# A change to a kernel

A Trainium2 kernel in raw Bass. Each change is traced through the code before it is run; then its result is given, and at the end why.

## The inputs

The reference program's inputs, by name, type and shape:

~~~text
L0_attn_a_x: float32 [4, 512, 256]
L0_attn_a_Wq: float32 [256, 1280]
L0_attn_a_Wdkv: float32 [256, 64]
L0_attn_a_Wkr: float32 [256, 64]
L0_attn_a_Wukv: float32 [64, 512]
L0_attn_a_Wo: float32 [256, 256]
L0_attn_b_residual: float32 [2, 256, 256]
L0_attn_b_W_in: float32 [256, 1344]
L0_attn_b_conv_w: float32 [768, 4]
L0_attn_b_conv_b: float32 [768]
L0_attn_b_A_log: float32 [64]
L0_attn_b_D: float32 [64]
L0_attn_b_dt_bias: float32 [64]
L0_attn_b_norm_w: float32 [512]
L0_attn_b_W_out: float32 [512, 256]
L0_attn_b_mup_vector: float32 [1344]
L0_ffn_W1: float32 [8, 256, 512]
L0_ffn_b1: float32 [8, 512]
L0_ffn_W2: float32 [8, 512, 512]
L0_ffn_b2: float32 [8, 512]
L0_ffn_W3: float32 [8, 512, 256]
L0_ffn_b3: float32 [8, 256]
L0_ffn_Wg: float32 [256, 8]
L0_ffn_bg: float32 [8]
~~~

## The kernel

This version passes the check below. Parts that the changes do not touch are left out, as marked.

~~~python
from contextlib import ExitStack
import numpy as np
import concourse.bass as bass
from concourse import mybir
F32 = mybir.dt.float32
F16 = mybir.dt.float16
BF16 = mybir.dt.bfloat16
I32 = mybir.dt.int32
ALU = mybir.AluOpType
ACT = mybir.ActivationFunctionType
AX = mybir.AxisListType
ds = bass.ds
P = 128
B, S, D = 4, 512, 256
NT = B * S // P
TB = S // P
KD = D // P
EPS = 1e-5
NH, DH, DR, LAT = 16, 16, 64, 64
HD = DH + DR
HALF = DR // 2
ATT_SCALE = float(HD) ** -0.5
NE, H1, TOPK = 8, 512, 2
ST = 2 * P
NSLOT = (B * S * TOPK + NE * (ST - 1)) // ST
# ... lines 26 to 32 stand in the diff
        self.nc, self.ctx, self.stage, self.sems = nc, ctx, stage, []
    def sb(self, name, shape, dt=F32):
        return self.ctx.enter_context(self.nc.sbuf_tensor(f"{self.stage}_{name}", shape, dt))
    def banks(self, n=8):
        return [self.ctx.enter_context(self.nc.psum_tensor(f"{self.stage}_bank{i}", [P, 512], F32)) for i in range(n)]
    def slab(self, name, size):
        self.sb(name + "_fit", [P, (-self.nc.sbuf_base) % 32 // 4 + 8])
        at = self.nc.sbuf_base + (-self.nc.sbuf_base) % 32
# ... lines 41 to 44 left out
    def sem(self, name):
        self.sems.append(self.ctx.enter_context(self.nc.semaphore(f"{self.stage}_{name}")))
        return self.sems[-1]
# ... lines 48 to 60 left out
def wait_alone(eng, sem, value, passed):
    eng.wait_ge(sem, value)
    eng.sem_inc(passed, 1)
class Chain:
    def __init__(self, eng, sem, passed=None):
        self.eng, self.sem, self.passed, self.base, self.n = eng, sem, passed, 0, 0
    def __call__(self, ins):
# ... lines 68 to 71 left out
        else:
            wait_alone(self.eng, self.sem, self.base + self.n, self.passed)
# ... lines 74 to 80 left out
class SplitWeights:
# ... lines 82 to 91 left out
    def scalar(self, act, g):
        for i in self.split_at(g):
            act.wait_ge(self.loaded[i], 16)
            act.activation(whole(self.parts[i][1]), whole(self.staged[i]), ACT.Copy).then_inc(self.high_ready, 1)
    def vector(self, dve, g):
        for i in self.split_at(g):
            dve.wait_ge(self.high_ready, i + 1)
            dve.tensor_tensor(whole(self.parts[i][2]), whole(self.staged[i]), whole(self.parts[i][1]),
                              ALU.subtract).then_inc(self.low_ready, 1)
    def gpsimd(self, pool):
        pass
def layer_norm_stage(nc, stage, X, XN, XTh, XTl, identf, make_alongside=None):
    G = NT // TB
    with ExitStack() as ctx:
# ... lines 106 to 113 left out
        bank = t.banks()
# ... lines 115 to 122 left out
        def _(dve):
            link = Chain(dve, ordered)
            for g in range(G + 1):
                if g < G:
                    for i in range(TB):
                        last = dve.bn_stats(stats[:, i, :], X[:, g * TB + i, :])
                    link(last)
                    for i in range(TB):
                        last = dve.bn_aggr(mv[:, i, :], stats[:, i, :])
# ... lines 132 to 142 left out
                if g:
                    for k in range(KD):
                        dve.wait_ge(high_ready, (g - 1) * KD + k + 1)
                        dve.tensor_tensor(XTl[:, k, tok(g - 1)], bank[(g - 1) % 2 * KD + k][:, :], XTh[:, k, tok(g - 1)],
                                          ALU.subtract).then_inc(low_ready, 1)
# ... lines 148 to 150 left out
        def _(act):
            for g in range(G + 1):
# ... lines 153 to 155 left out
                if g:
                    for k in range(KD):
                        act.wait_ge(xpose_ready, (g - 1) * KD + k + 1)
                        act.activation(XTh[:, k, tok(g - 1)], bank[(g - 1) % 2 * KD + k][:, :], ACT.Copy).then_inc(high_ready, 1)
# ... lines 160 to 179 left out
def constants_stage(nc, x, cos, sin, X, identf, identb, upper_neg, cosT, sinT):
    with ExitStack() as ctx:
# ... lines 182 to 185 left out
        def _(sp):
            sp.dma_start(X[:, :, :], x.rearrange("b (t p) d -> p (b t) d", p=P)).then_inc(loaded, 16)
            sp.dma_start(cosT[:, :], cos).then_inc(loaded, 16)
            sp.dma_start(sinT[:, :], sin).then_inc(loaded, 16)
            sp.wait_ge(loaded, 48)
        @block.gpsimd
        def _(pool):
            pool.memset(identf[:, :], 0.0).then_inc(cleared, 1)
            pool.memset(upper_neg[:, :], 0.0).then_inc(cleared, 1)
            pool.wait_ge(cleared, 2)
            pool.affine_select(out=identf[:, :], in_=identf[:, :], compare_op=ALU.not_equal, fill=1.0, base=0,
                               pattern=[[-1, P]], channel_multiplier=1).then_inc(made, 1)
            pool.affine_select(out=upper_neg[:, :], in_=upper_neg[:, :], compare_op=ALU.is_ge, fill=-1e30, base=0,
                               pattern=[[-1, P]], channel_multiplier=1).then_inc(made, 1)
# ... lines 200 to 217 stand in the diff
        pth, ptl = t.sb("pth", [P, 2, 10 * P], F16), t.sb("ptl", [P, 2, 10 * P], F16)
        nmax = t.sb("nmax", [P, 2, TB])
        rinv = t.sb("rinv", [P, TB])
# ... lines 221 to 228 stand in the diff
        first_drained, second_drained = sem("first_drained"), sem("second_drained")
        summed, rope_high, rope_low = sem("summed"), sem("rope_high"), sem("rope_low")
        moved = [sem(f"moved{i}") for i in range(2)]
        lat_high, qn_high, kn_high, v_high, oT_high = (sem(n) for n in ("lat_high", "qn_high", "kn_high", "v_high", "oT_high"))
        score_ready, max_ready, prob_ready = sem("score_ready"), sem("max_ready"), sem("prob_ready")
# ... lines 234 to 246 stand in the diff
                pr = g // 2 + 2
                return ("pair", pr) if pr < NPR else None
            name = {1: "oT", 3: "op", 5: "lat", 7: "qn", 9: "kn", 11: "kr", 13: "v"}.get(h)
            n = b - 1 if h < 5 else b + 1
            return (name, n) if name and 0 <= n < B else None
        done = START + [job_at(g) for g in range(NG) if job_at(g)] + [("oT", B - 1), ("op", B - 1)]
        nth = {job: n for n, job in enumerate(done)}
        nth_second = {job: n for n, job in enumerate(j for j in done if j[0] != "lat")}
        turn = {job: n for n, job in enumerate(j for j in done if j[0] in ("pair", "kr"))}
        def wait_drained(eng, job):
            eng.wait_ge(first_drained, nth[job] + 1)
# ... lines 258 to 322 stand in the diff
            def project(out, wh, wl, at, width, b):
                tok = slice(b * S, (b + 1) * S)
                for k in range(KD):
                    ins = product3(pe, out, (wh[:, k, at:at + width], wl[:, k, at:at + width]), (XTh[:, k, tok], XTl[:, k, tok]),
                                   k == 0, k == KD - 1)
                return ins
# ... lines 329 to 347 left out
            def wait_inputs(job):
                what, n = job
                if what in ("kn", "v"):
                    wait_drained(pe, ("lat", n))
                if what == "oT":
                    pe.wait_ge(out_copied, (n + 1) * NH)
# ... lines 354 to 379 left out
            def second_half(job):
# ... lines 381 to 390 left out
                elif what == "qn":
                    ins = project(bank[1][:, :], wxh, wxl, QN_AT + P, P, n)
                elif what == "kn":
                    ins = keys(1)
                elif what == "v":
                    ins = values(1)
                elif what == "oT":
                    ins = turn_output(n, 1)
                else:
# ... lines 400 to 417 stand in the diff
                at, n = chunks[c]
                pe.wait_ge(prob_ready, 3 * g + c + 1)
                if 3 * g + c >= 2:
                    pe.wait_ge(pT_low, 3 * g + c - 1)
                bk = bank[5 + (3 * g + c) % 2]
                for j in range(n // P):
                    ins = pe.transpose(bk[:, j * P:(j + 1) * P], prob[:, g % 2, at + j * P:at + (j + 1) * P], identf[:, :])
                ins.then_inc(pT_ready, 1)
            def weigh_values(g):
                b, h = divmod(g, NH)
# ... lines 428 to 466 left out
        def _(act):
# ... lines 468 to 475 left out
            def high_probs(g, c):
                at, n = chunks[c]
                act.wait_ge(pT_ready, 3 * g + c + 1)
                act.activation(pth[:, g % 2, at:at + n], bank[5 + (3 * g + c) % 2][:, 0:n], ACT.Copy).then_inc(pT_high, 1)
            def high_half(job, x):
                what, n = job
                if what not in ("lat", "qn", "kn", "v", "oT") or (what == "lat" and x):
                    return
                if x == 0:
# ... lines 485 to 496 stand in the diff
                else:
                    act.activation(oTh[:, x, :], bank[x][:, :], ACT.Copy).then_inc(oT_high, 1)
            def high_rope(job):
                what, n = job
                if what not in ("pair", "kr"):
                    return
                r = turn[job]
                act.wait_ge(summed, r + 1)
                if what == "kr":
                    ins = act.activation(KA[:, n % 2, :], rope[:, r % 2, :], ACT.Copy)
                else:
                    if n >= 2:
                        act.wait_ge(moved[n % 2], moved_by(n - 2))
# ... lines 510 to 517 left out
            for g in range(NG):
                job, last, more = job_at(g), job_at(g - 1) if g else None, g + 1 < NG
# ... lines 520 to 536 left out
        def _(dve):
            dve.memset(zeros[:, :], 0.0).then_inc(zeros_made, 1)
            dve.memset(vh[:, :, :, :, DH:DH + 1], 1.0).then_inc(ones_made, 1)
            dve.memset(vl[:, :, :, :, DH:DH + 1], 0.0).then_inc(ones_made, 1)
            def maxima(g, u):
                bk, tiles = units[u]
                dve.wait_ge(score_ready, 3 * g + u + 1)
# ... lines 544 to 547 left out
            def low_probs(g, c):
                at, n = chunks[c]
                dve.wait_ge(pT_high, 3 * g + c + 1)
                dve.tensor_tensor(ptl[:, g % 2, at:at + n], bank[5 + (3 * g + c) % 2][:, 0:n], pth[:, g % 2, at:at + n],
                                  ALU.subtract).then_inc(pT_low, 1)
# ... lines 553 to 555 left out
            def invert_sums(g):
                dve.wait_ge(out_ready, g + 1)
                dve.reciprocal(rinv[:, :].unsqueeze(2), outputs(g)[:, :, DH:DH + 1]).then_inc(inverted, 1)
            def normalise(g):
                b, h = divmod(g, NH)
                dve.wait_ge(inverted, g + 1)
                dve.tensor_tensor(O[:, b % 2, :, h * DH:(h + 1) * DH], outputs(g)[:, :, 0:DH],
                                  rinv[:, :].unsqueeze(2).broadcast_to([P, TB, DH]), ALU.mult).then_inc(out_copied, 1)
            def drain(job, x):
# ... lines 565 to 572 left out
                if what in ("pair", "kr"):
# ... lines 574 to 576 left out
                    to = turned[:, r % 2, x, :]
                    if what == "kr":
                        ins = dve.scalar_tensor_tensor(to, bank[x][:, :], ATT_SCALE, table[:, :], ALU.mult, ALU.mult)
                    else:
                        ins = dve.tensor_tensor(to, bank[x][:, :], table[:, :], ALU.mult)
                elif what == "op":
                    xt = X[:, n * TB + 2 * x:n * TB + 2 * x + 2, :].rearrange("p i d -> p (i d)")
                    ins = dve.tensor_tensor(xt, bank[x][:, :], xt, ALU.add)
                elif what == "lat":
                    dve.wait_ge(lat_high, n + 1)
# ... lines 587 to 596 stand in the diff
                    tiles = slice(2 * x, 2 * x + 2)
                    ins = dve.tensor_tensor(vl[:, n % 2, tiles, :, 0:DH], bank[x][:, :].rearrange("p (i h d) -> p i h d", i=2, d=DH),
                                            vh[:, n % 2, tiles, :, 0:DH], ALU.subtract)
                else:
                    dve.wait_ge(oT_high, 2 * n + x + 1)
                    ins = dve.tensor_tensor(oTl[:, x, :], bank[x][:, :], oTh[:, x, :], ALU.subtract)
                ins.then_inc(second_drained if x else first_drained, 1)
            for job in START:
# ... lines 605 to 608 left out
            for g in range(NG):
                job, last, more = job_at(g), job_at(g - 1) if g else None, g + 1 < NG
# ... lines 611 to 613 left out
                if last:
                    drain(last, 1)
# ... lines 616 to 633 left out
        def _(pool):
            def sum_rope(job):
# ... lines 636 to 639 left out
                wait_alone(pool, first_drained, nth[job] + 1, passed)
                wait_alone(pool, second_drained, nth_second[job] + 1, passed)
                if r >= 2:
                    wait_alone(pool, rope_high, r - 1, passed)
                pool.tensor_tensor(rope[:, r % 2, :], turned[:, r % 2, 0, :], turned[:, r % 2, 1, :], ALU.add).then_inc(summed, 1)
            def low_rope(job):
                what, n = job
                if what not in ("pair", "kr"):
                    return
# ... lines 649 to 666 stand in the diff
            for g in range(NG):
# ... lines 668 to 677 stand in the diff
    identf = c["identf"]
    with ExitStack() as ctx:
        t = Tensors(nc, ctx, stage)
        sb, sem = t.sb, t.sem
        W = sb("W", [P, NE * 2 * WCOLS], F16)
        b12, b3b = sb("b12", [P, 2, NE * KH]), sb("b3b", [P, NE, D])
        wg, bg = sb("wg", [P, KD, NE]), sb("bg", [P, NE])
        wgh, wgl = sb("wgh", [P, KD, NE], F16), sb("wgl", [P, KD, NE], F16)
# ... lines 686 to 693 left out
        XTh, XTl = (t.at(n, [P, 2, KD, S], F16, second + i * 2 * KD * S * 2) for i, n in enumerate(("XTh", "XTl")))
# ... lines 695 to 702 left out
        tile_start, before, ones = sb("tile_start", [P, NSLOT]), sb("before", [P, P], BF16), sb("ones", [P, P], BF16)
# ... lines 704 to 719 left out
        bank = t.banks()
        loaded, biases = sem("loaded"), sem("biases")
        weights = [sem(f"weights{e}") for e in range(NE)]
# ... lines 723 to 751 left out
        def _(sp):
            sp.dma_start(wg[:, :, :], ins["L0_ffn_Wg"].rearrange("(k p) n -> p k n", p=P)).then_inc(loaded, 16)
            sp.dma_start(bg[:, :], ins["L0_ffn_bg"].unsqueeze(0).broadcast_to([P, NE])).then_inc(loaded, 16)
            def expert(e):
                sp.dma_start(W[:, e * 2 * WCOLS:(e + 1) * 2 * WCOLS], split_w[e, :, :]).then_inc(weights[e], 16)
            expert(0)
            for g in range(G):
                sp.wait_ge(norm_dve, g + 1)
                sp.wait_ge(norm_act, g + 1)
                sp.dma_start(group_rows(xn_rows[1:, :], g), XN[:, g * TB:(g + 1) * TB, :]).then_inc(xn_stored, 16)
# ... lines 762 to 764 left out
            sp.dma_start(b3b[:, :, :], ins["L0_ffn_b3"].unsqueeze(0).broadcast_to([P, NE, D])).then_inc(biases, 16)
# ... lines 766 to 770 left out
            for e in range(NE):
                sp.wait_ge(weights[e], 16)
# ... lines 773 to 775 left out
            for g in range(G):
                for k in range(TOPK):
# ... lines 778 to 780 left out
                    sp.dma_start(back[:, i % 4, :, :], group_rows(y_rows[1 + k * B * S:, :], g)).then_inc(back_loaded[i % 4], 16)
        @block.gpsimd
        def _(pool):
# ... lines 784 to 788 left out
            pool.iota(expert_m8[:, :, :], [[0, NT], [1, NE]], base=-NE, **exact).then_inc(made, 1)
            pool.iota(tile_start[:, :], [[ST, NSLOT]], base=0, **exact).then_inc(made, 1)
            pool.iota(rows16[:, :], [[1, P]], base=0, **exact).then_inc(made, 1)
            pool.iota(spare_f[:, :], [[1, C]], base=1 + TOPK * B * S, **exact).then_inc(made, 1)
# ... lines 793 to 826 left out
        def _(pe):
            def turn(g):
# ... lines 829 to 854 left out
            pe.matmul(bank[6][:, 0:NT * NE], ones[:, :], flat, start=True, stop=True).then_inc(ranks_ready, 1)
            pe.matmul(bank[5][:, 0:NT * NE], before[:, :], flat, start=True, stop=True).then_inc(ranks_ready, 1)
# ... lines 857 to 893 left out
            def layer3(j):
# ... lines 895 to 897 left out
                for a in range(2):
                    for k in range(KH):
                        rows = slice(a * P, (a + 1) * P)
# ... lines 901 to 916 left out
        def _(act):
# ... lines 918 to 922 left out
            def copy_turned(g):
                if g >= 2:
                    act.wait_ge(logits_ready, g - 1)
                for k in range(KD):
                    act.wait_ge(xpose_ready, g * KD + k + 1)
                    act.activation(XTh[:, g % 2, k, :], bank[g % 2 * KD + k][:, :], ACT.Copy).then_inc(xt_high, 1)
            act.wait_ge(loaded, 32)
            act.activation(wgh[:, :, :], wg[:, :, :], ACT.Copy).then_inc(wg_high, 1)
# ... lines 931 to 950 left out
            def high_in(j):
                act.wait_ge(xT_ready, j + 1)
                act.activation(xTh[:, :, :].rearrange("p k n -> p (k n)"), bank[0][:, :], ACT.Copy).then_inc(xT_high, 1)
# ... lines 954 to 965 left out
            if out is not None:
                for g in range(G):
                    act.wait_ge(added, (g + 1) * TOPK * TB)
                    act.dma_start(group_rows(out.rearrange("b s d -> (b s) d"), g),
                                  X[:, g * TB:(g + 1) * TB, :]).then_inc(stored, 16)
                act.wait_ge(stored, 16 * G)
        @block.vector
        def _(dve):
# ... lines 974 to 992 left out
            def low_turned(g):
                if g >= 2:
                    dve.wait_ge(logits_ready, g - 1)
                for k in range(KD):
                    dve.wait_ge(xt_high, g * KD + k + 1)
                    dve.tensor_tensor(XTl[:, g % 2, k, :], bank[g % 2 * KD + k][:, :], XTh[:, g % 2, k, :],
                                      ALU.subtract).then_inc(xt_low, 1)
            statistics(0)
            dve.wait_ge(wg_high, 1)
            dve.tensor_tensor(wgl[:, :, :], wg[:, :, :], wgh[:, :, :], ALU.subtract).then_inc(wg_low, 1)
# ... lines 1003 to 1016 left out
            dve.tensor_tensor(logit[:, :, :], logit[:, :, :], wide(col[:, :]), ALU.subtract).then_inc(shifted, 1)
# ... lines 1018 to 1081 left out
            def split(layer, j):
                for u in range(2):
                    dve.wait_ge(gelu_ready[layer], 2 * j + u + 1)
                    half = slice(2 * u, 2 * u + 2)
# ... lines 1086 to 1117 left out
SH, SP_, SS, SK = 64, 8, 128, 4
SD = SH * SP_
CONV = SD + 2 * SS
CB = CONV // P
PROJ = SD + CONV + SH
XB = SD // P
LOG_TERMS = 8
UNSCALE = 2.0 ** -14
class SsmWeights:
    def __init__(self, t, ins, scratch, wih, wil, conv_w, conv_b, dt_bias, neg_a, d_col):
        self.ins, self.wih, self.wil, self.conv_w, self.conv_b = ins, wih, wil, conv_w, conv_b
# ... lines 1129 to 1134 left out
    def sync(self, sp):
        ins, loaded = self.ins, self.loaded
# ... lines 1137 to 1139 left out
        for half in range(2):
            rows = slice(half * SH, (half + 1) * SH)
# ... lines 1142 to 1203 left out
def ssm_project_stage(nc, XTh, XTl, weights, outs, identf):
    wih, wil, conv_w, conv_b, dt_bias, neg_a = weights[:-1]
    zs, skip, dtx, Bt, G, CT, FT, Etok, dec, piece = outs
# ... lines 1207 to 1210 left out
    with ExitStack() as ctx:
        t = Tensors(nc, ctx, "proj")
        sb, sem = t.sb, t.sem
# ... lines 1214 to 1225 left out
        bank = t.banks()
# ... lines 1227 to 1232 left out
        def _(pe):
# ... lines 1234 to 1291 left out
            def turn(rows, bks, chunks):
# ... lines 1293 to 1389 left out
        def _(dve):
# ... lines 1391 to 1427 left out
            def decays():
# ... lines 1429 to 1439 left out
                dve.tensor_tensor(flat(lo16), poly, flat(hi16), ALU.subtract).then_inc(s["lo_done"], 1)
# ... lines 1441 to 1452 left out
        def _(pool):
# ... lines 1454 to 1457 left out
            wait_alone(pool, s["da_done"], 1, s["passed"])
# ... lines 1459 to 1467 left out
            wait_alone(pool, s["turned"], 4 * PAIRS, s["passed"])
            with pool.Fori(0, NT) as n:
                wait_alone(pool, s["xt_done"], n + 3, s["passed"])
# ... lines 1471 to 1474 left out
        def _(sp):
            for part, (src, done) in enumerate(((hi16, "hi_done"), (lo16, "lo_done"))):
                sp.wait_ge(s[done], 1)
                for bb in range(2):
                    for r in range(PAIRS):
                        sp.dma_start(piece[part * SH:(part + 1) * SH, 2 * r + bb, :], src[bb * SH:(bb + 1) * SH, r, :]).then_inc(s["pieces"], 16)
            sp.wait_ge(s["pieces"], 4 * PAIRS * 16)
def ssm_heads_stage(nc, X, inputs, weights):
    zs, skip, dtx, Bt, G, CT, FT, Etok, dec, piece = inputs
    wo, identf4, one_hot, select, eps, windows = weights
    RING, WINDOWS, Q = 4, windows.shape[1], SH // TB
# ... lines 1486 to 1489 left out
    with ExitStack() as ctx:
        t = Tensors(nc, ctx, "ssm")
        sb, sem = t.sb, t.sem
# ... lines 1493 to 1500 left out
        bank = t.banks(4)
# ... lines 1502 to 1511 left out
        def mult_count(qn, j):
            heads, name = (dve_heads, "mult_dve") if j % Q in dve_heads else (pool_heads, "mult_pool")
# ... lines 1514 to 1531 left out
        def _(pe):
# ... lines 1533 to 1573 left out
            def quarter(b, q, finish):
                qn = b * TB + q
                first, last = is_static(q, 0), is_static(q, TB - 1)
                fb, fc, n = finished(b, q)
                for j in range(Q):
# ... lines 1579 to 1581 left out
                    if j == 0:
                        pe.wait_ge(s["y_read"], qn + 1)
                    pe.wait_ge(s["window_done"], b * SH + h + 1)
                    wait_alone(pe, *mult_count(qn, j), s["pe_passed"])
# ... lines 1586 to 1616 left out
        def _(act):
            def keep(fb, fc, n):
                act.wait_ge(s["decay_psum"], n + 1)
                act.activation(select_q[:, :], one(select, fb % 2 * XB + fc), ACT.Copy).then_inc(s["select_kept"], 1)
                act.wait_ge(s["inter_psum"], n + 1)
                act.wait_ge(s["state_done"], (fb + 1) * NS + 1)
                act.activation(Sq[:, :, :], states[:, :, ds(fc * P, P)], ACT.Copy).then_inc(s["state_kept"], 1)
            def keep_decay(n):
                act.wait_ge(s["decay_psum"], n + 2)
                act.wait_ge(s["inter_read"], n + 1)
                act.activation(decay[:, :], bank[2][:, P:], ACT.Copy).then_inc(s["decay_kept"], 1)
# ... lines 1628 to 1631 left out
            def root(b, n):
                act.wait_ge(s["ss_read"], n + 2)
                act.wait_ge(s["rstd_done"], b)
                act.activation(sd[:, :], ssum[:, :], ACT.Sqrt, scale=1.0 / SD, bias=eps[:, :]).then_inc(s["sd_done"], 1)
            def quarter(b, q, finish):
                first = is_static(q, 0)
                fb, fc, n = finished(b, q)
                for j in range(Q):
# ... lines 1640 to 1643 left out
                    act.activation(windows[:, j % WINDOWS, :, AT:AT + SP_], dtx[:, ds(b * TB, TB), ds(h * SP_, SP_)],
                                   ACT.Copy).then_inc(s["window_done"], 1)
                    if first and j in (1, 7, 10):
                        v = b * NS + (1, 7, 10).index(j)
                        act.wait_ge(s["upd_psum"], v + 1)
                        act.activation(Bq[:, :], one(Bt, v), ACT.Copy).then_inc(s["b_kept"], 1)
# ... lines 1650 to 1663 left out
        def _(dve):
# ... lines 1665 to 1673 left out
            def scan(b, q, j):
                dve.wait_ge(s["bc_ready"], b * SH + q * Q + j + 1)
# ... lines 1676 to 1680 left out
            def read_block(fb, fc, n, qn):
                dve.wait_ge(s["y_done"], qn * Q + RING)
# ... lines 1683 to 1706 left out
            def add_outputs(b, n):
# ... lines 1708 to 1713 left out
                for half in range(2):
                    dve.wait_ge(s["out_psum"], b * 2 - 1 + half)
# ... lines 1716 to 1721 left out
            def quarter(b, q, finish):
                qn = b * TB + q
                first, last = is_static(q, 0), is_static(q, TB - 1)
# ... lines 1725 to 1752 left out
        def _(pool):
            pool.sem_inc(s["mult_pool"], len(pool_heads))
            pool.sem_inc(s["mixed"], 1)
            def gate(fb, fc, n):
                wait_alone(pool, s["inter_read"], n + 2, s["passed"])
                wait_alone(pool, s["y_read"], n + 1 + TB, s["passed"])
                block_g = one(g, fc)
                pool.tensor_tensor(block_g[:, P:], block_g[:, P:], carried[:, :], ALU.add).then_inc(s["mixed"], 1)
                wait_alone(pool, s["mixed"], n + 2, s["passed"])
                pool.tensor_tensor(block_g, block_g, one(zs, fb * XB + fc), ALU.mult).then_inc(s["gated"], 1)
            def quarter(b, q, finish):
                qn = b * TB + q
                first = is_static(q, 0)
                fb, fc, n = finished(b, q)
                for j in range(Q):
                    if j in pool_heads:
                        gh = b * SH + q * Q + j
                        wait_alone(pool, s["scan_done"], gh + 3, s["passed"])
                        wait_alone(pool, s["y_done"], gh + 1, s["passed"])
                        pool.tensor_tensor(GL[:, j % RING, :, :], L[:, j % RING, :, :], G[:, ds(b * TB, TB), :],
                                           ALU.mult).then_inc(s["mult_pool"], 1)
                    if first and j in (0, 5, 8):
                        i = (0, 5, 8).index(j)
                        v = b * NS + i
                        wait_alone(pool, s["upd_psum"], v + 1, s["passed"])
# ... lines 1778 to 1784 left out
def ssm_layer(nc, ins, X, c):
    with ExitStack() as ctx:
# ... lines 1787 to 1790 left out
                  t.sb("piece", [2 * SH, B, S], F16))
        with ExitStack() as inner:
            t = Tensors(nc, inner, "ssmi")
            XTh, XTl = t.sb("XTh", [P, KD, B * S], F16), t.sb("XTl", [P, KD, B * S], F16)
            weights = (t.sb("wih", [P, KD, PROJ], F16), t.sb("wil", [P, KD, PROJ], F16), t.sb("conv_w", [P, CB, SK]),
                       t.sb("conv_b", [P, CB]), t.sb("dt_bias", [P, 1]), t.sb("neg_a", [P, 1]), t.sb("d_col", [P, XB]))
            scratch = inputs[0][:, 0:NT // 2, :].rearrange("p a n -> p (a n)")
            layer_norm_stage(nc, "ln2", X, None, XTh, XTl, c["identf"], lambda t: SsmWeights(t, ins, scratch, *weights))
            ssm_project_stage(nc, XTh, XTl, weights, inputs, c["identf"])
        t = Tensors(nc, ctx, "ssmh")
        weights = (t.sb("wo", [P, XB, D]), t.sb("identf4", [P, TB, P]), t.sb("one_hot", [P, SH], F16),
# ... lines 1802 to 1808 stand in the diff
        cosT, sinT = t.sb("cosT", [P, S]), t.sb("sinT", [P, S])
        constants_stage(nc, ins["x"], ins["cos"], ins["sin"], X, c["identf"], identb, upper_neg, cosT, sinT)
        pair = lambda name, shape: (t.sb(name + "h", shape, F16), t.sb(name + "l", shape, F16))
        XTh, XTl = pair("XT", [P, KD, B * S])
        wr, wt, wx = pair("wr", [P, KD, NH * DR]), pair("wt", [P, KD, NH * DR]), pair("wx", [P, KD, NH * DH + LAT + 4 * DR])
        wu, wo = pair("wu", [LAT, NH * 2 * DH]), pair("wo", [P, KD, D])
        rows = lambda a: a.rearrange("(k p) n -> p k n", p=P)
        parts = [
            (rows(ins["att_turned"][0]), *wr), (rows(ins["att_turned"][1]), *wt), (rows(ins["att_mixed"]), *wx),
# ... lines 1818 to 1824 stand in the diff
        X = t.sb("X", [P, NT, D])
        c = {"identf": t.sb("identf", [P, P])}
        split_w = nc.dram_tensor("split_w", [NE, P, 2 * WCOLS], F16, kind="Internal").ap()
        xn_rows = nc.dram_tensor("xn_rows", [1 + B * S, D], F32, kind="Internal").ap()
# ... lines 1829 to 1835 stand in the diff
def rope_tables():
    inv_freq = np.float32(1.0) / np.power(np.float32(10000.0), np.arange(0, DR, 2, dtype=np.float32) / np.float32(DR))
    freqs = np.arange(S, dtype=np.float32)[:, None] * inv_freq[None, :]
    cos, sin = np.cos(freqs).T, np.sin(freqs).T
    return np.concatenate([cos, cos] * 2), np.concatenate([-sin, sin] * 2)
_INS = ["L0_attn_a_Wo", "L0_attn_b_W_in",
        "L0_attn_b_conv_w", "L0_attn_b_conv_b", "L0_attn_b_A_log", "L0_attn_b_D", "L0_attn_b_dt_bias", "L0_attn_b_norm_w",
        "L0_attn_b_W_out", "L0_attn_b_mup_vector", "L0_ffn_b1", "L0_ffn_b2", "L0_ffn_b3", "L0_ffn_Wg", "L0_ffn_bg"]
def attention_weights(Wq, Wdkv, Wkr, Wukv):
    Wq, Wdkv, Wkr, Wukv = (np.asarray(w) for w in (Wq, Wdkv, Wkr, Wukv))
    q = Wq.reshape(D, NH, HD)
    rope, nope = q[:, :, DH:], q[:, :, :DH].reshape(D, NH * DH)
# ... lines 1848 to 1852 left out
def expert_pieces(W1, W2, W3):
    rows = lambda w: np.asarray(w).reshape(NE, -1, P, w.shape[2]).transpose(0, 2, 1, 3).reshape(NE, P, -1)
    one = np.concatenate([rows(W1), rows(W2), rows(W3)], axis=2)
    return one.reshape(NE, P, PIECES, PIECE).transpose(0, 2, 1, 3)
def kernel(**inputs):
# ... lines 1858 to 1865 left out
    for name, a in arrays.items():
        given[f"in_{name}"] = np.ascontiguousarray(a)
        placed[name] = nc.dram_tensor(f"in_{name}", given[f"in_{name}"].shape, mybir.dt.from_np(given[f"in_{name}"].dtype),
                                      kind="ExternalInput").ap()
# ... lines 1870 to 1873 left out
~~~

## The check

Each version is built for the chip and then run in the instruction-level simulator with its race detector on. The run must end, and the outputs must be finite and agree with the reference within bounds. A version can fail by a data race, a semaphore race, a deadlock, NaN or inf, wrong values, a read of memory that it has not written, or a refusal by the build. The simulator fills memory that was never written with NaN and refuses most reads of bytes that still belong to an earlier tile.

## Change 1, to the kernel above

~~~diff
--- before.py
+++ after.py
@@ -26,7 +26,7 @@
 KH = H1 // P
 W2_AT, W3_AT = KD * H1, KD * H1 + KH * H1
 WCOLS = W3_AT + KH * D
-PIECES = 8
+PIECES = 4
 PIECE = WCOLS // PIECES
 class Tensors:
     def __init__(self, nc, ctx, stage):
@@ -200,18 +200,18 @@
             pool.wait_ge(made, 2)
             pool.tensor_copy(identb[:, :], identf[:, :]).then_inc(made, 1)
             pool.wait_ge(made, 3)
-def attention_stage(nc, X, XTh, XTl, weights, identf, identb, upper_neg, cosT, sinT, ffn_w, split_w, xn_rows):
+def attention_stage(nc, X, XTh, XTl, weights, identf, identb, upper_neg, cosT, sinT, ffn_w, split_w, nope, xn_rows):
     (wrh, wrl), (wth, wtl), (wxh, wxl), (wuh, wul), (woh, wol) = weights
     QN_AT, LAT_AT, KR_AT, KT_AT = 0, NH * DH, NH * DH + LAT, NH * DH + LAT + P
     NG, NPR = B * NH, B * NH // 2
     QK = DR + 3 * DH
     with ExitStack() as ctx:
         t = Tensors(nc, ctx, "att")
-        QA, QB, KB = (t.sb(n, [P, 4, S], F16) for n in ("QA", "QB", "KB"))
+        Q, KB = t.sb("Q", [P, NH, 2, S], F16), t.sb("KB", [P, NH, S], F16)
         KA, krl = t.sb("KA", [P, 2, S], F16), t.sb("krl", [DR, S], F16)
         turned, rope = t.sb("turned", [P, 2, 2, S]), t.sb("rope", [P, 2, S])
         pair = t.sb("pair", [P, 2, 2, S], F16)
-        qnh, qnl, knh, knl = (t.sb(n, [P, 2, 2, S], F16) for n in ("qnh", "qnl", "knh", "knl"))
+        qnh, qnl, knh, knl = (t.sb(n, [P, 2, S], F16) for n in ("qnh", "qnl", "knh", "knl"))
         ckh, ckl = t.sb("ckh", [LAT, S], F16), t.sb("ckl", [LAT, S], F16)
         vh, vl = (t.sb(n, [P, 2, TB, NH, DH + 1], F16) for n in ("vh", "vl"))
         prob = t.sb("prob", [P, 2, 10 * P])
@@ -221,8 +221,7 @@
         O = t.sb("O", [P, 2, TB, D])
         oTh, oTl = t.sb("oTh", [P, KD, S], F16), t.sb("oTl", [P, KD, S], F16)
         zeros = t.sb("zeros", [1, D])
-        piece = t.sb("piece", [P, 3, PIECE])
-        piece_h, piece_l = t.sb("piece_h", [P, 3, PIECE], F16), t.sb("piece_l", [P, 3, PIECE], F16)
+        piece, halves = t.sb("piece", [P, 2, PIECE]), t.sb("halves", [P, 2, 2, PIECE], F16)
         bank = t.banks()
         sem = t.sem
         first_ready, second_ready = sem("first_ready"), sem("second_ready")
@@ -234,13 +233,14 @@
         pT_ready, pT_high, pT_low = sem("pT_ready"), sem("pT_high"), sem("pT_low")
         out_ready, inverted, out_copied = sem("out_ready"), sem("inverted"), sem("out_copied")
         passed, zeros_made, rows_cleared, ones_made = sem("passed"), sem("zeros_made"), sem("rows_cleared"), sem("ones_made")
-        piece_in, piece_out = [[sem(f"piece_{what}{i}") for i in range(3)] for what in ("in", "out")]
+        piece_in, piece_out = [[sem(f"piece_{what}{i}") for i in range(2)] for what in ("in", "out")]
+        nope_out, nope_in = sem("nope_out"), [sem(f"nope_in{i}") for i in range(2)]
         piece_high, piece_low = sem("piece_high"), sem("piece_low")
         block = t.block()
         units = [(2, [(3, 0)]), (3, [(2, 0)]), (4, [(1, 0), (0, 2 * P)])]
         p_at = {3: 0, 2: 4 * P, 1: 7 * P, 0: 9 * P}
         chunks = [(0, 4 * P), (4 * P, 3 * P), (7 * P, 3 * P)]
-        START = [("lat", 0), ("kr", 0), ("pair", 0), ("qn", 0), ("kn", 0), ("pair", 1), ("v", 0)]
+        START = [("qn", 0), ("lat", 0), ("kn", 0), ("kr", 0), ("pair", 0), ("pair", 1), ("v", 0)]
         def job_at(g):
             b, h = divmod(g, NH)
             if h % 2 == 0:
@@ -258,65 +258,89 @@
             if job in nth_second:
                 eng.wait_ge(second_drained, nth_second[job] + 1)
         def moved_by(pr):
-            b, p = divmod(pr, NH // 2)
-            return 16 * (b * 74 + (p // 2 + 1) * 18 + 2)
+            return 16 * 4 * (pr // 2 + 1)
+        HALF_IN = 16 * 7
         @block.sync
         def _(sp):
             sp.wait_ge(zeros_made, 1)
             sp.dma_start(xn_rows[0:1, :], zeros[:, :]).then_inc(rows_cleared, 16)
             def load(n):
                 e, q = divmod(n, PIECES)
-                sp.dma_start(piece[:, n % 3, :], ffn_w[e, q, :, :]).then_inc(piece_in[n % 3], 16)
+                sp.dma_start(piece[:, n % 2, :], ffn_w[e, q, :, :]).then_inc(piece_in[n % 2], 16)
             def store(n):
                 e, q = divmod(n, PIECES)
-                at = q * PIECE
-                sp.wait_ge(piece_high, n + 1)
-                sp.dma_start(split_w[e, :, at:at + PIECE], piece_h[:, n % 3, :]).then_inc(piece_out[n % 3], 16)
                 sp.wait_ge(piece_low, n + 1)
-                sp.dma_start(split_w[e, :, WCOLS + at:WCOLS + at + PIECE], piece_l[:, n % 3, :]).then_inc(piece_out[n % 3], 16)
+                sp.dma_start(split_w[e, :, :].rearrange("p (x n) -> p x n", x=2)[:, :, q * PIECE:(q + 1) * PIECE],
+                             halves[:, n % 2, :, :]).then_inc(piece_out[n % 2], 16)
+            def put_nope(job):
+                what, b = job
+                wait_drained(sp, job)
+                if b:
+                    sp.wait_ge(nope_in[1], HALF_IN * b)
+                for x, part in enumerate((qnh, qnl) if what == "qn" else (knh, knl)):
+                    sp.dma_start(nope[what == "kn", x, :, :].rearrange("(t p) n -> p t n", p=P), part[:, :, :]).then_inc(nope_out, 16)
+            def get_nope(job, half):
+                what, b = job
+                heads = slice(half * NH // 2, (half + 1) * NH // 2)
+                if b:
+                    sp.wait_ge(score_ready, 3 * (b * NH - NH // 2 * (1 - half)))
+                sp.wait_ge(nope_out, 64 * b + (64 if what == "kn" else 32))
+                for r, x in enumerate((0, 0, 1) if what == "qn" else (0, 1, 0)):
+                    rows = slice(DR + r * DH, DR + (r + 1) * DH)
+                    to = Q[rows, heads, 1, :] if what == "qn" else KB[rows, heads, :]
+                    sp.dma_start(to, nope[what == "kn", x, half * P:(half + 1) * P, :].rearrange("(h d) n -> d h n", d=DH)
+                                 ).then_inc(nope_in[half], 16)
+            def get_keys(b, half):
+                heads = slice(half * NH // 2, (half + 1) * NH // 2)
+                sp.wait_ge(rope_low, turn["kr", b] + 1)
+                sp.dma_start(KB[0:DR, heads, :], krl[:, :].unsqueeze(1).broadcast_to([DR, NH // 2, S])).then_inc(nope_in[half], 16)
             def assemble(pr):
-                b, p = divmod(pr, NH // 2)
-                arrived = moved[pr % 2]
-                if pr >= 2:
-                    sp.wait_ge(score_ready, 3 * (2 * pr - 2))
-                if p == 0:
-                    wait_drained(sp, ("qn", b))
-                    wait_drained(sp, ("kn", b))
-                if p < 2:
-                    sp.wait_ge(rope_low, turn["kr", b] + 1)
-                for x in range(2):
-                    h = 2 * p + x
-                    slot, tile, row = h % 4, h // 8, h % 8 * DH
-                    rows = slice(row, row + DH)
-                    for part, k in ((qnh, 0), (qnh, 1), (qnl, 2)):
-                        sp.dma_start(QB[DR + k * DH:DR + (k + 1) * DH, slot, :], part[rows, b % 2, tile, :]).then_inc(arrived, 16)
-                    for part, k in ((knh, 0), (knl, 1), (knh, 2)):
-                        sp.dma_start(KB[DR + k * DH:DR + (k + 1) * DH, slot, :], part[rows, b % 2, tile, :]).then_inc(arrived, 16)
-                    if p < 2:
-                        sp.dma_start(KB[0:DR, slot, :], krl[:, :]).then_inc(arrived, 16)
+                p = pr % (NH // 2)
+                if pr >= NH // 2:
+                    sp.wait_ge(score_ready, 3 * (2 * pr + 2 - NH))
                 sp.wait_ge(rope_high, turn["pair", pr] + 1)
                 for x in range(2):
-                    slot, rows = (2 * p + x) % 4, slice(x * DR, (x + 1) * DR)
-                    sp.dma_start(QA[0:DR, slot, :], pair[rows, pr % 2, 0, :]).then_inc(arrived, 16)
-                    sp.dma_start(QB[0:DR, slot, :], pair[rows, pr % 2, 0, :]).then_inc(arrived, 16)
+                    rows = slice(x * DR, (x + 1) * DR)
+                    sp.dma_start(Q[0:DR, 2 * p + x, :, :], pair[rows, pr % 2, 0, :].unsqueeze(1).broadcast_to([DR, 2, S])
+                                 ).then_inc(moved[pr % 2], 16)
                 sp.wait_ge(rope_low, turn["pair", pr] + 1)
                 for x in range(2):
-                    slot, rows = (2 * p + x) % 4, slice(x * DR, (x + 1) * DR)
-                    sp.dma_start(QA[DR:2 * DR, slot, :], pair[rows, pr % 2, 1, :]).then_inc(arrived, 16)
-            for n in range(3):
-                load(n)
+                    rows = slice(x * DR, (x + 1) * DR)
+                    sp.dma_start(Q[DR:2 * DR, 2 * p + x, 0, :], pair[rows, pr % 2, 1, :]).then_inc(moved[pr % 2], 16)
+            put_nope(("qn", 0))
+            put_nope(("kn", 0))
+            get_nope(("qn", 0), 0)
+            get_keys(0, 0)
+            get_nope(("kn", 0), 0)
             assemble(0)
+            load(0)
+            load(1)
             assemble(1)
             for g in range(NG):
-                if g >= 1:
-                    store(g - 1)
-                    if g + 2 < NG:
-                        load(g + 2)
+                b, h = divmod(g, NH)
                 if g % 2 == 0 and g >= 2 and g // 2 + 1 < NPR:
                     assemble(g // 2 + 1)
-            store(NG - 1)
-            for i in range(3):
-                sp.wait_ge(piece_out[i], 32 * ((NG - 1 - i) // 3 + 1))
+                if h == 1:
+                    get_nope(("qn", b), 1)
+                if h == 3:
+                    get_nope(("kn", b), 1)
+                    get_keys(b, 1)
+                if b + 1 < B:
+                    if h == 9:
+                        put_nope(("qn", b + 1))
+                    if h == 11:
+                        put_nope(("kn", b + 1))
+                        get_nope(("qn", b + 1), 0)
+                    if h == 13:
+                        get_keys(b + 1, 0)
+                        get_nope(("kn", b + 1), 0)
+                if g % 2:
+                    n = g // 2
+                    store(n)
+                    if n + 2 < NE * PIECES:
+                        load(n + 2)
+            for i in range(2):
+                sp.wait_ge(piece_out[i], 16 * (NE * PIECES // 2))
             sp.wait_ge(rows_cleared, 16)
         @block.tensor
         def _(pe):
@@ -400,18 +424,19 @@
                     ins = project_output(1)
                 ins.then_inc(second_ready, 1)
             def scores(g, u):
-                b, slot = g // NH, g % 4
+                b, h = divmod(g, NH)
                 if u == 0 and g % 2 == 0:
                     pe.wait_ge(moved[g // 2 % 2], moved_by(g // 2))
                     pe.wait_ge(rope_high, turn["kr", b] + 1)
+                    pe.wait_ge(nope_in[h // (NH // 2)], HALF_IN * (b + 1))
                 if g >= 1:
                     pe.wait_ge(prob_ready, 3 * (g - 1) + u + 1)
                 bk, tiles = units[u]
                 for i, at in tiles:
                     n, q = (i + 1) * P, slice(i * P, (i + 1) * P)
                     out = bank[bk][:, at:at + n]
-                    pe.matmul(out, QA[:, slot, q], KA[:, b % 2, 0:n], start=True, stop=False)
-                    pe.matmul(out, QB[0:QK, slot, q], KB[0:QK, slot, 0:n], start=False, stop=False)
+                    pe.matmul(out, Q[:, h, 0, q], KA[:, b % 2, 0:n], start=True, stop=False)
+                    pe.matmul(out, Q[0:QK, h, 1, q], KB[0:QK, h, 0:n], start=False, stop=False)
                     ins = pe.matmul(out[:, n - P:n], identb[:, :], upper_neg[:, :], start=False, stop=True)
                 ins.then_inc(score_ready, 1)
             def transpose_probs(g, c):
@@ -485,12 +510,14 @@
                     act.wait_ge(first_ready, nth[job] + 1)
                 else:
                     act.wait_ge(second_ready, nth_second[job] + 1)
+                if what in ("qn", "kn") and n:
+                    act.wait_ge(nope_out, 64 * (n - 1) + (64 if what == "kn" else 32))
                 if what == "lat":
                     act.activation(ckh[:, :], bank[0][0:LAT, :], ACT.Copy).then_inc(lat_high, 1)
                 elif what == "qn":
-                    act.activation(qnh[:, n % 2, x, :], bank[x][:, :], ACT.Copy).then_inc(qn_high, 1)
+                    act.activation(qnh[:, x, :], bank[x][:, :], ACT.Copy).then_inc(qn_high, 1)
                 elif what == "kn":
-                    act.activation(knh[:, n % 2, x, :], bank[x][:, :], ACT.Copy, scale=ATT_SCALE).then_inc(kn_high, 1)
+                    act.activation(knh[:, x, :], bank[x][:, :], ACT.Copy, scale=ATT_SCALE).then_inc(kn_high, 1)
                 elif what == "v":
                     act.activation(vh[:, n % 2, 2 * x:2 * x + 2, :, 0:DH],
                                    bank[x][:, :].rearrange("p (i h d) -> p i h d", i=2, d=DH), ACT.Copy).then_inc(v_high, 1)
@@ -587,10 +614,10 @@
                     ins = dve.tensor_tensor(ckl[:, :], bank[0][0:LAT, :], ckh[:, :], ALU.subtract)
                 elif what == "qn":
                     dve.wait_ge(qn_high, 2 * n + x + 1)
-                    ins = dve.tensor_tensor(qnl[:, n % 2, x, :], bank[x][:, :], qnh[:, n % 2, x, :], ALU.subtract)
+                    ins = dve.tensor_tensor(qnl[:, x, :], bank[x][:, :], qnh[:, x, :], ALU.subtract)
                 elif what == "kn":
                     dve.wait_ge(kn_high, 2 * n + x + 1)
-                    ins = dve.scalar_tensor_tensor(knl[:, n % 2, x, :], bank[x][:, :], ATT_SCALE, knh[:, n % 2, x, :], ALU.mult,
+                    ins = dve.scalar_tensor_tensor(knl[:, x, :], bank[x][:, :], ATT_SCALE, knh[:, x, :], ALU.mult,
                                                    ALU.subtract)
                 elif what == "v":
                     dve.wait_ge(v_high, 2 * n + x + 1)
@@ -649,18 +676,22 @@
                 r = turn[job]
                 wait_alone(pool, rope_high, r + 1, passed)
                 if what == "kr":
+                    if n:
+                        for half in range(2):
+                            wait_alone(pool, nope_in[half], HALF_IN * n, passed)
                     ins = pool.tensor_tensor(krl[:, :], rope[0:DR, r % 2, :], KA[0:DR, n % 2, :], ALU.subtract)
                 else:
                     ins = pool.tensor_tensor(pair[:, n % 2, 1, :], rope[:, r % 2, :], pair[:, n % 2, 0, :], ALU.subtract)
                 ins.then_inc(rope_low, 1)
             def high_piece(n):
-                wait_alone(pool, piece_in[n % 3], 16 * (n // 3 + 1), passed)
-                if n >= 3:
-                    wait_alone(pool, piece_out[n % 3], 32 * (n // 3), passed)
-                pool.tensor_copy(piece_h[:, n % 3, :], piece[:, n % 3, :]).then_inc(piece_high, 1)
+                wait_alone(pool, piece_in[n % 2], 16 * (n // 2 + 1), passed)
+                if n >= 2:
+                    wait_alone(pool, piece_out[n % 2], 16 * (n // 2), passed)
+                pool.tensor_copy(halves[:, n % 2, 0, :], piece[:, n % 2, :]).then_inc(piece_high, 1)
             def low_piece(n):
                 wait_alone(pool, piece_high, n + 1, passed)
-                pool.tensor_tensor(piece_l[:, n % 3, :], piece[:, n % 3, :], piece_h[:, n % 3, :], ALU.subtract).then_inc(piece_low, 1)
+                pool.tensor_tensor(halves[:, n % 2, 1, :], piece[:, n % 2, :], halves[:, n % 2, 0, :],
+                                   ALU.subtract).then_inc(piece_low, 1)
             for job in START:
                 sum_rope(job)
                 low_rope(job)
@@ -668,10 +699,10 @@
                 last = job_at(g - 1) if g else None
                 if last:
                     sum_rope(last)
-                high_piece(g)
-                if last:
                     low_rope(last)
-                low_piece(g)
+                if g % 2 == 0:
+                    high_piece(g // 2)
+                    low_piece(g // 2)
 def ffn_stage(nc, stage, ins, X, split_w, xn_rows, y_rows, row_moves, c, out):
     G, C = NT // TB, NSLOT * ST // P
     PAIR = TOPK * NT
@@ -1802,7 +1833,7 @@
                    t.sb("select", [P, 2 * XB, P]), t.sb("eps", [P, 1]), t.sb("windows", [P, 2, TB, 2 * P - SP_]))
         ssm_out_weights_stage(nc, ins, *weights)
         ssm_heads_stage(nc, X, inputs, weights)
-def attention_layer(nc, ins, X, c, ffn_w, split_w, xn_rows):
+def attention_layer(nc, ins, X, c, ffn_w, split_w, nope, xn_rows):
     with ExitStack() as ctx:
         t = Tensors(nc, ctx, "attw")
         identb, upper_neg = t.sb("identb", [P, P], BF16), t.sb("upper_neg", [P, P], BF16)
@@ -1818,7 +1849,7 @@
             (ins["att_up"], *wu), (rows(ins["L0_attn_a_Wo"]), *wo)]
         layer_norm_stage(nc, "ln0", X, None, XTh, XTl, c["identf"], lambda t: SplitWeights(t, parts))
         attention_stage(nc, X, XTh, XTl, (wr, wt, wx, wu, wo), c["identf"], identb, upper_neg, cosT, sinT, ffn_w,
-                        split_w, xn_rows)
+                        split_w, nope, xn_rows)
 def build(nc, ins, out):
     with ExitStack() as ctx:
         t = Tensors(nc, ctx, "main")
@@ -1829,7 +1860,8 @@
         y_rows = nc.dram_tensor("y_rows", [1 + TOPK * B * S + NSLOT * ST // P, D], F32, kind="Internal").ap()
         row_moves = [[[ctx.enter_context(nc.semaphore(f"ffn{n}_{what}{i}")) for i in range(2)]
                       for what in ("xs_loaded", "y_stored")] for n in (1, 2)]
-        attention_layer(nc, ins, X, c, ins["ffn_w"], split_w, xn_rows)
+        nope = nc.dram_tensor("nope", [2, 2, NH * DH, S], F16, kind="Internal").ap()
+        attention_layer(nc, ins, X, c, ins["ffn_w"], split_w, nope, xn_rows)
         ffn_stage(nc, "ffn1", ins, X, split_w, xn_rows, y_rows, row_moves[0], c, None)
         ssm_layer(nc, ins, X, c)
         ffn_stage(nc, "ffn2", ins, X, split_w, xn_rows, y_rows, row_moves[1], c, out)
~~~

### Trace

1. Hunks in order.
- `PIECES` goes from 8 to 4. `WCOLS` = 1024+2048+1024 = 4096, so `PIECE` = 1024 and there are 32 pieces.
- Tiles: `Q` [P,16,2,512] and `KB` [P,16,512] replace the four-slot QA, QB and KB. The `qnh`..`knl` tiles lose their batch parity. `piece` has two slots, and `halves` joins high and low.
- Semaphores: `piece_in` and `piece_out` have two slots; `nope_out` is a single semaphore; `nope_in` has two.
- `START` is reordered, and `moved_by` and `HALF_IN` are new counts.
- The sync queue gets `put_nope`, `get_nope`, `get_keys` and a new loop.
- PE `scores` indexes by head and waits on `nope_in`.
- ACT waits on `nope_out`; DVE indices follow the new shapes.
- Pool waits on `nope_in` before `krl`, and makes one piece every second head.
- A DRAM tensor `nope` [2,2,256,512] is passed down.

2. Space. `Q` is 32 KiB and `KB` 16 KiB, against 12 KiB for the three old tiles: +36. The four nope tiles drop from 16 to 8 KiB. Pieces go from 12 to 16 KiB. The net is +32 KiB. The printed tiles of the attention stage come to about 135 KiB, and those around it (X, XT, weights, tables) to about 62 KiB, so roughly 196 KiB. The Trainium skill's SBUF page gives about 208 KiB usable. Some allocations are in left-out lines, but the margin seems enough.

3. Are the layouts right? `qnh[:, x, :]` goes to rows x*128+p through `"(t p) n -> p t n"`. Head h has rows h*16..h*16+15, and `half * P` covers heads 8*half..8*half+7, so `"(h d) n -> d h n"` gives [16,8,512], matching `Q[rows, heads, 1, :]`. Rows 64..111 hold qh,qh,ql against kh,kl,kh, and `QK` = 64+48 = 112. All rows read by the second matmul are written: 0..63 by `assemble` and `get_keys`, 64..111 by `get_nope`. The first matmul reads `Q[:, h, 0, q]`: rows 0..63 by the first DMA, 64..127 by the last. Partitions come from dim 0 of the SBUF pattern throughout.

4. Counts. Per half and batch, `nope_in[half]` gets three qn, one key and three kn DMAs: 7*16 = 112 = `HALF_IN`. `scores` waits for 112*(b+1), the full count. Could a later batch's increments help meet it? Half 0 of b+1 is issued after `score_ready` reaches 3*(16b+8), which PE reaches only past its wait for 112*(b+1). Half 1 of batch b waits for 3*16b, likewise. This semaphore is sound.

5. `moved`: two DMAs plus two per pair make 64, and `moved_by(pr)` = 64*(pr//2+1). `high_rope` for pair n waits for `moved_by(n - 2)` on that parity, and `assemble` follows `rope_high` of its own pair. Hence the next 64 never mix with the previous. Slot reuse in `Q`: pair 8 waits for `score_ready` 3*2 = 6, heads 0 and 1 done. That closes it.

6. Pieces. Pool makes piece n at g = 2n; SP stores at g = 2n+1 and loads n+2. The store waits for `piece_low`, after which both reads of `piece` slot n%2 are over. `high_piece(2)` waits for `piece_out[0]` >= 16. The last wait is 16*16 = 256 for 16 stores per slot. The counts agree.

7. Deadlock? At the start SP waits for qn 0 and kn 0 drained; kn needs lat, which now precedes it. `get_keys(0,0)` needs `rope_low` of kr 0, whose pool pass has no nope wait when n = 0. At head 12 of batch 0 pool waits for both halves at 112; half 1 was issued at h = 1 and h = 3. ACT's qn 1 needs `nope_out` 32, issued at the start. No cycle shows.

8. `nope_out`, first trip. `put_nope(("qn", 0))` issues two DMAs, each `.then_inc(nope_out, 16)`. Next is `put_nope(("kn", 0))`: its only wait is `wait_drained(sp, job)` since `if b:` is false, and then two more DMAs on the same `nope_out`. Only afterwards does `get_nope(("qn", 0), 0)` run `sp.wait_ge(nope_out, 64 * b + (64 if what == "kn" else 32))`, which is 32.

9. What does 32 prove with four DMAs, 64 counts, possibly in flight? Does the drained wait for kn order the qn stores as complete? `wait_drained` rests on `first_drained` and `second_drained`, incremented by DVE after PSUM work; for n = 0 the `and n:` guard leaves out any ACT wait on `nope_out`. So nothing has waited for the qn stores. The DMA page of the Trainium skill says completion is not FIFO per issuing engine, and that DMAs in flight sharing a semaphore can fill one another's count. The two kn DMAs may supply increments toward 32 while a qn store is still landing.

10. Middle trip. At h = 9, qn 1 is put; at h = 11, kn 1 is put and then `get_nope(("qn", 1), 0)` waits for 96. ACT's kn 1 waits for `nope_out` 64, so earlier counts are complete by then, but qn 1 and kn 1 together own 64..128. The wait for 96 has the same ambiguity. The last trip, b = 3, waits for 224 out of 256 likewise. The kn waits use the full 64 multiples and are sound.

11. ACT's `act.wait_ge(nope_out, 64 * (n - 1) + ...)` for qn 1 asks for 32 before overwriting `qnh`. By its place in the code it follows scores that needed `nope_in[0]` 112, and SP's kn get waited for 64 before that; so the data is safe there. That does not help the first wait of SP on 32, which precedes everything.

12. Other hazards. `put_nope` for b+1 overwrites DRAM rows read by half 1 of b; `sp.wait_ge(nope_in[1], HALF_IN * b)` with the new b orders it, and half 0 was needed by scores before qn b+1 could be drained. `krl` is rewritten after both halves' 112*n. No further data race appears.

13. Weighing. The only fault found is the shared `nope_out`: the wait at 32 is issued with four unordered increments outstanding, so different increments can meet it, in all four batches. The consequent stale DRAM read is the same fault seen through memory; the semaphore reading is met first, at the wait itself. The forecast is a semaphore race; the remaining doubt is whether the detector takes DMAs of one queue as completing in order.

Verdict before the run: it fails with a semaphore race (chance of passing: 17 in 100).

### Result

The version failed with a semaphore race.

~~~text
SemaphoreRace: SP (I-337) waits for semaphore $156 att_nope_out >= 32, which can be met by SP (I-330) (incremented it to 16), SP (I-331) (incremented it to 32) and also by SP (I-334) (incremented it to 48), SP (I-335) (incremented it to 64): on hardware the wait may pass after either.
~~~

## Trying a fix

Steps 8 to 10 found it: I-330 and I-331 are the qn stores, I-334 and I-335 the kn stores, and I-337 is the wait for 32. The ACT wait for 64 * (n - 1) + 32 asks for a partial count too. Both need whole batches of 64.

~~~diff
--- before.py
+++ after.py
@@ -285,5 +285,5 @@
                 if b:
                     sp.wait_ge(score_ready, 3 * (b * NH - NH // 2 * (1 - half)))
-                sp.wait_ge(nope_out, 64 * b + (64 if what == "kn" else 32))
+                sp.wait_ge(nope_out, 64 * (b + 1))
                 for r, x in enumerate((0, 0, 1) if what == "qn" else (0, 1, 0)):
                     rows = slice(DR + r * DH, DR + (r + 1) * DH)
@@ -512,5 +512,5 @@
                     act.wait_ge(second_ready, nth_second[job] + 1)
                 if what in ("qn", "kn") and n:
-                    act.wait_ge(nope_out, 64 * (n - 1) + (64 if what == "kn" else 32))
+                    act.wait_ge(nope_out, 64 * n)
                 if what == "lat":
                     act.activation(ckh[:, :], bank[0][0:LAT, :], ACT.Copy).then_inc(lat_high, 1)
~~~

Each get_nope follows both put_nope calls of its batch, so 64 * (b + 1) is reachable and counts all four stores. The next batch's stores come after SP passed that wait. ACT needs only the previous batch's total, long issued, so no cycle appears. No space or semaphore is added. The risk left is a second fault, such as the reordered START against bank waits in left-out lines. Chance of passing: 85 in 100.

The patched version passed the check.

The pass confirms that whole-batch waits remove the race and bring no deadlock in the simulator; the patched version was not run on a chip. It cures the fault with more order than needed: each first-half qn read now waits for the kn stores too. The second-half qn reads already followed SP's wait for 64 * b + 64 in the kn `get_nope` of the first half. "Both need whole batches of 64" is too strong, since separate semaphores for the qn stores and the kn stores would do, and ACT's wait, as step 11 saw, already comes after SP's kn get wait for the full count. No run tested the ACT hunk alone.

## Why change 1 failed

The message carries the deciding rule, and the Trainium skill's DMA page agrees: DMA completion is not FIFO per issuing engine, and DMAs in flight sharing a semaphore can fill one another's count. Before the change there was no round trip through DRAM: `assemble` copied `qnh` to `knl` straight from SBUF after `wait_drained`. By that page a chip could be harmed too: the qn read of `nope` could fetch bytes not yet landed (not run).

The trace in hindsight. The forecast was right, by the right cause. Steps 8 and 9 decided it, and step 10 carried it to the later batches. Step 11 saw that ACT's data is safe, yet its partial count on the shared semaphore was also worth mending. Steps 11 and 12, on ACT following the scores and on half 0 being read before qn of the next batch is drained, lean on left-out lines of the PE and ACT loops. The pass of the patched version settles, for the simulator, the doubts about space, deadlock, `moved` and the piece counts. No second fault showed.

To carry over. When two batches of DMA stores share one semaphore and a reader waits for only the first batch's total, check whether anything waits for that total before the second batch is issued; waiting for the data that feeds the second batch does not show that the first has landed, unless the engine that made that data had waited for that total, itself or through other engines.
